# A change to a kernel

A Trainium2 kernel in raw Bass. Each change is traced through the code before it is run; then its result is given, and at the end why.

## The inputs

The reference program's inputs, by name, type and shape:

~~~text
L0_attn_X: float32 [2, 1024, 512]
L0_attn_Wq: float32 [512, 512]
L0_attn_Wk: float32 [512, 128]
L0_attn_Wv: float32 [512, 128]
L0_attn_Wo: float32 [512, 512]
L0_ffn_W: float32 [512, 512]
L0_ffn_bias: float32 [512]
L0_ffn_A: float32 [16, 16, 512]
L0_ffn_Bf: float32 [16, 512, 16]
L0_ffn_coeffs: float32 [16]
L0_ffn_scales: float32 [16]
L1_attn_bv_q: float32 [4, 128]
L1_attn_bv_k: float32 [4, 128]
L1_attn_bv_v: float32 [4, 128]
L1_ffn_router_w: float32 [512, 16]
L1_ffn_router_b: float32 [16]
L1_ffn_router_bias: float32 [16]
L1_ffn_ew1: float32 [16, 512, 128]
L1_ffn_eb1: float32 [16, 128]
L1_ffn_ew2: float32 [16, 512, 128]
L1_ffn_eb2: float32 [16, 128]
L1_ffn_ew3: float32 [16, 128, 512]
L1_ffn_eb3: float32 [16, 512]
L1_ffn_sw1: float32 [512, 256]
L1_ffn_sb1: float32 [256]
L1_ffn_sw2: float32 [512, 256]
L1_ffn_sb2: float32 [256]
L1_ffn_sw3: float32 [256, 512]
L1_ffn_sb3: float32 [512]
~~~

## The kernel

This version passes the check below. Parts that the changes do not touch are left out, as marked.

~~~python
from contextlib import ExitStack
import numpy as np
import concourse.bass as bass
from concourse import mybir
F32 = mybir.dt.float32
F32R = mybir.dt.float32r
ALU = mybir.AluOpType
ACT = mybir.ActivationFunctionType
AX = mybir.AxisListType
P = 128
B, T, D = 2, 1024, 512
NB = B * T // P
TB = T // P
KT = D // P
H, HKV, DH = 32, 8, 16
G = H // HKV
HALF = DH // 2
QK = D + HKV * DH
# ... lines 19 to 25 left out
TILES = (2 * B * T + E * (TL - 1)) // TL
MOST = B * T // TL
# ... lines 28 to 31 left out
CH = 512
NCH = B * T // CH
STACK = 4 * DH
SHIFT_ROW = 96
ROWS = SHIFT_ROW + 2
class Buffers:
    pass
def f32(ap):
    return ap.bitcast(F32)
def semaphores(nc, ctx, phase, names):
    return {name: ctx.enter_context(nc.semaphore(f"{phase}_{name}")) for name in names.split()}
# ... lines 43 to 62 left out
def phase_weights(nc, d, r, w):
    with ExitStack() as ctx:
        sb = lambda n, s, t=F32: ctx.enter_context(nc.sbuf_tensor(n, s, t))
        wqkv = sb("wqkv_raw", [P, KT, QK + HKV * DH])
# ... lines 67 to 76 left out
        s = semaphores(nc, ctx, "w", "x_in qkv_in low_in wl_in const_in kscaled qkv_done hi_done "
# ... lines 78 to 108 left out
        def _(pool):
            nc.gpsimd.memset(r.V[:], 1.0).then_inc(s["ones"], 1)
            pool.wait_ge(s["qkv_in"], 48)
            nc.gpsimd.tensor_scalar(wqkv[:, :, D:QK], wqkv[:, :, D:QK], DH ** -0.5, None, ALU.mult).then_inc(s["kscaled"], 1)
# ... lines 113 to 115 left out
        def _(dve):
# ... lines 117 to 127 left out
            nc.vector.tensor_copy(r.mask_r[:], r.mask[:].rearrange("p (a s) -> p a s", a=1).broadcast_to([P, G, P])).then_inc(s["idr"], 1)
# ... lines 129 to 141 left out
                last.then_inc(s["turned_done"], 1)
            pe.wait_ge(s["bwT_done"], 2)
            pe.wait_ge(s["wl_in"], 16)
            for k in range(KT):
                for h in range(2):
                    nc.tensor.matmul(folded[k][:], am[:, h, k * P:(k + 1) * P], bwT[:, h], start=(h == 0), stop=False,
                                     skip_group_check=True)
                for o in range(KT):
                    last = nc.tensor.matmul(folded[k][:, o * P:(o + 1) * P], wl[:, o, k * P:(k + 1) * P], r.ident[:],
                                            start=False, stop=(o == KT - 1), skip_group_check=True)
                last.then_inc(s["folded_done"], 1)
    return s
def split_matmuls(nc, out, lhs, rhs, k):
    (lh, ll), (rh, rl) = lhs, rhs
    nc.tensor.matmul(out, lh, rh, start=(k == 0), stop=False)
    nc.tensor.matmul(out, lh, rl, start=False, stop=False)
    return nc.tensor.matmul(out, ll, rh, start=False, stop=(k == KT - 1))
def phase_project(nc, d, r, w):
    with ExitStack() as ctx:
        sb = lambda n, s, t=F32: ctx.enter_context(nc.sbuf_tensor(n, s, t))
        wo = sb("wo_raw", [P, KT, D])
        stats = sb("stats", [P, 2, 6])
        moments = sb("moments", [P, 2, 2])
        std = sb("std", [P, 2])
        rstd = sb("rstd", [P, 2])
        xn = sb("xn", [P, 2, D])
        xT_h = [sb(f"xT_h{i}", [P, KT, P], F32R) for i in range(2)]
        xT_l = [sb(f"xT_l{i}", [P, KT, P], F32R) for i in range(2)]
        by_cos = sb("by_cos", [P, QK])
        by_sin = sb("by_sin", [P, QK])
        turned = sb("turned", [P, 2, QK])
        qkT_h = sb("qkT_h", [P, 2, QT, P], F32R)
        qkT_l = sb("qkT_l", [P, 2, QT, P], F32R)
        ps = lambda n: ctx.enter_context(nc.psum_tensor(n, [P, D], F32))
        x_turn = [ps("x_turn0"), ps("x_turn1")]
# ... lines 177 to 183 stand in the diff
        def _(dve):
            def statistics(n, par):
                nc.vector.bn_stats(stats[:, par], r.Y[:, n]).then_inc(s["stats_done"], 1)
            def norm(n, par):
                nc.vector.bn_aggr(moments[:, par], stats[:, par]).then_inc(s["moments_done"], 1)
                dve.wait_ge(s["std_done"], n + 1)
                nc.vector.reciprocal(rstd[:, par:par + 1], std[:, par:par + 1]).then_inc(s["rstd_done"], 1)
                dve.wait_ge(s["rstd_done"], n + 1)
                nc.vector.tensor_scalar(xn[:, par], r.Y[:, n], moments[:, par, 0:1], rstd[:, par:par + 1],
                                        ALU.subtract, ALU.mult).then_inc(s["xn_ready"], 1)
            def low_half(n, par):
                dve.wait_ge(s["xhi_ready"], n + 1)
                nc.vector.tensor_tensor(xT_l[par][:], x_turn[par][:].rearrange("p (k t) -> p k t", k=KT),
                                        f32(xT_h[par][:]), ALU.subtract).then_inc(s["xlo_ready"], 1)
            def rope_products(n):
                for ps_, a, b, ready, done in ((q_ps, 0, D, s["q_done"], s["qmul_done"]), (kv_ps, D, QK, s["kv_done"], s["kmul_done"])):
                    dve.wait_ge(ready, n + 1)
                    if a == 0 and not (isinstance(n, int) and n == 0):
                        dve.wait_ge(s["rot_done"], n * 2)
                    heads = (b - a) // DH
                    src = ps_[:, 0:b - a].rearrange("p (h x c) -> p h x c", x=2, c=HALF)
                    for table, out in ((r.cos, by_cos), (r.sin, by_sin)):
                        fac = table[:, n].rearrange("p (a x c) -> p a x c", a=1, x=2).broadcast_to([P, heads, 2, HALF])
                        last = nc.vector.tensor_tensor(
                            out[:, a:b].rearrange("p (h x c) -> p h x c", x=2, c=HALF), src, fac, ALU.mult)
                    last.then_inc(done, 1)
            def add_linear(n):
                dve.wait_ge(s["lin_done"], n + 1)
                dve.wait_ge(s["bias_added"], n + 1)
                nc.vector.tensor_tensor(r.Y[:, n], lin_ps[:], r.Y[:, n], ALU.add).then_inc(s["lin_added"], 1)
            def low_qk(n, par):
                dve.wait_ge(s["qhi_ready"], n + 1)
                nc.vector.tensor_tensor(qkT_l[:, par, 0:KT], q_turn[:].rearrange("p (k t) -> p k t", k=KT),
                                        f32(qkT_h[:, par, 0:KT]), ALU.subtract)
                nc.vector.tensor_tensor(qkT_l[:, par, KT], k_turn[:, 0:P],
                                        f32(qkT_h[:, par, KT]), ALU.subtract).then_inc(s["qlo_ready"], 1)
# ... lines 220 to 240 left out
        def _(act):
# ... lines 242 to 249 left out
            def keep_v(n):
                act.wait_ge(s["kmul_done"], n + 1)
                nc.scalar.copy(r.V[:, n, :, 0:DH], kv_ps[:, P:2 * P].rearrange("p (h c) -> p h c", c=DH)).then_inc(s["v_read"], 1)
            def high_qk(n, k, par):
                act.wait_ge(s["qk_turned"], n + 1)
                if not (isinstance(n, int) and n < 2):
                    act.wait_ge(stored[par], k * 32)
                nc.scalar.copy(qkT_h[:, par, 0:KT], q_turn[:].rearrange("p (k t) -> p k t", k=KT))
                nc.scalar.copy(qkT_h[:, par, KT], k_turn[:, 0:P]).then_inc(s["qhi_ready"], 1)
            root(0, 0)
            root(1, 1)
            high_half(0, 0)
            def step(n, k, par):
                static = isinstance(n, int)
                if not static or n + 1 < NB:
                    high_half(n + 1, 1 - par)
                if not static or n + 2 < NB:
                    root(n + 2, par)
                keep_v(n)
                if not static or n >= 1:
                    high_qk(n - 1, k if par else k - 1, 1 - par)
                if static and n == 1:
                    act.wait_ge(s["wo_in"], 16)
                    nc.scalar.copy(w.o_h[:], wo[:]).then_inc(s["wo_hi"], 1)
            blocks(act, NB, step)
            high_qk(NB - 1, (NB - 1) // 2, 1)
        @block.gpsimd
        def _(pool):
            def add_bias(n):
                pool.wait_ge(s["xn_ready"], n + 1)
                nc.gpsimd.tensor_tensor(r.Y[:, n], r.Y[:, n], r.bias[:], ALU.add).then_inc(s["bias_added"], 1)
            def rotate(n, par):
                pool.wait_ge(s["kmul_done"], n + 1)
                if not (isinstance(n, int) and n < 2):
                    pool.wait_ge(s["qk_turned"], n - 1)
                c = by_cos[:].rearrange("p (h x c) -> p h x c", x=2, c=HALF)
                sn = by_sin[:].rearrange("p (h x c) -> p h x c", x=2, c=HALF)
# ... lines 287 to 292 stand in the diff
                if not isinstance(n, int) or n + 1 < NB:
                    add_bias(n + 1)
                rotate(n, par)
                if isinstance(n, int) and n in beside:
                    i = beside.index(n)
                    pool.wait_ge(s["wo_hi"], 1)
                    nc.gpsimd.tensor_tensor(w.o_l[:, i], wo[:, i], f32(w.o_h[:, i]), ALU.subtract).then_inc(s["wo_lo"], 1)
            blocks(pool, NB, step)
        @block.tensor
        def _(pe):
            def turn_x(n, par):
                pe.wait_ge(s["xn_ready"], n + 1)
                if not (isinstance(n, int) and n < 2):
                    pe.wait_ge(s["xlo_ready"], n - 1)
                for k in range(KT):
                    last = nc.tensor.transpose(x_turn[par][:, k * P:(k + 1) * P], xn[:, par, k * P:(k + 1) * P], r.ident[:])
                last.then_inc(s["x_turned"], 1)
            def project(n, par):
                first = isinstance(n, int) and n == 0
                pe.wait_ge(s["xlo_ready"], n + 1)
                for out, cols, wh, wlo, free, done in (
                        (q_ps[:], (0, D), w.qkv_h, w.qkv_l, s["qmul_done"], s["q_done"]),
                        (kv_ps[:, 0:2 * P], (D, QK + P), w.qkv_h, w.qkv_l, s["v_read"], s["kv_done"]),
                        (lin_ps[:], (0, D), w.l_h, w.l_l, s["lin_added"], s["lin_done"])):
                    if not first:
                        pe.wait_ge(free, n)
                    for k in range(KT):
                        last = split_matmuls(nc, out, (xT_h[par][:, k], xT_l[par][:, k]),
                                             (wh[:, k, cols[0]:cols[1]], wlo[:, k, cols[0]:cols[1]]), k)
                    last.then_inc(done, 1)
            def turn_qk(n, par):
                pe.wait_ge(s["rot_done"], 2 * n + 2)
                if not (isinstance(n, int) and n == 0):
                    pe.wait_ge(s["qlo_ready"], n)
                for k in range(KT):
                    nc.tensor.transpose(q_turn[:, k * P:(k + 1) * P], turned[:, par, k * P:(k + 1) * P], r.ident[:])
                nc.tensor.transpose(k_turn[:, 0:P], turned[:, par, D:QK], r.ident[:]).then_inc(s["qk_turned"], 1)
            turn_x(0, 0)
            def step(n, k, par):
                static = isinstance(n, int)
                if not static or n + 1 < NB:
                    turn_x(n + 1, 1 - par)
                project(n, par)
                if not static or n >= 1:
                    turn_qk(n - 1, 1 - par)
            blocks(pe, NB, step)
            turn_qk(NB - 1, 1)
        @block.sync
# ... lines 341 to 346 stand in the diff
                                 f32(src[:, par])).then_inc(stored[par], 16)
# ... lines 348 to 354 stand in the diff
    out = []
    for tb in range(TB):
        for sc in range(tb * P // CH + 1):
            w = min((tb + 1) * P - sc * CH, CH)
            heads = 4 if w <= CH // 4 else 2 if w <= CH // 2 else 1
            out += [(tb, sc, h, heads, w) for h in range(0, G, heads)]
    return sorted(out, key=lambda m: m[0] >= CH // P)
def phase_attention(nc, d, r):
    U, M = units(), max_units()
    NU, NM = len(U), len(M)
# ... lines 365 to 371 stand in the diff
    DIAG = [u for u, (tc, sb) in enumerate(U) if sb * P >= tc * CH]
    ND = len(DIAG)
    M_LATE = [m[0] for m in M].index(CH // P)
    LAST0 = CH // P - 1
    COPY_O0 = LAST0 + LAG + 1
    TURN_O0 = COPY_O0 + 1
    COPY_O1 = LAG
    TURN_O1 = COPY_O1 + 1
# ... lines 380 to 387 stand in the diff
        shift = sb_("shift", [P, G * TB])
        shiftT_h = sb_("shiftT_h", [G * TB, P], F32R)
        shiftT_l = sb_("shiftT_l", [G * TB, P], F32R)
        o_sb = sb_("o_sb", [P, 2, CH])
        rden = sb_("rden", [P, CH // P, G])
        s_ps = [ctx.enter_context(nc.psum_tensor(f"s_ps{i}", [P, 2, CH], F32)) for i in range(2)]
# ... lines 394 to 400 stand in the diff
        shift_in = [s["shift_in0"], s["shift_in1"], s["shift_in2"]]
        block = ctx.enter_context(nc.Block())
        def width(u):
            tc, sb = U[u]
            off = max(0, sb * P - tc * CH)
            return tc, sb, off
        @block.sync
# ... lines 408 to 433 stand in the diff
                if not static or g + 1 < NG:
# ... lines 435 to 456 stand in the diff
                    if not (isinstance(g, int) and g < 2):
                        pool.wait_ge(s["pv_done"], (g - 1) * NU)
                    take_v(g + 1, (par + 1) % NBUF)
                for i, u in enumerate(DIAG):
                    tc, sb, off = width(u)
                    pool.wait_ge(s["exped"], 2 * NU * g + 2 * u + 2)
                    pool.sem_inc(s["mask_go"], 1)
                    blk = probs[u % 3][:, :, off:off + P]
                    nc.gpsimd.affine_select(out=blk, in_=blk, compare_op=ALU.is_ge, fill=0.0, base=0,
                                            pattern=[[0, G], [1, P]], channel_multiplier=-1).then_inc(s["masked"], 1)
            blocks(pool, NG, step, 2, 2, NBUF)
        @block.scalar
        def _(act):
            def copy_o(g, tc):
                act.wait_ge(s["pv_done"], NU * g + (LAST0 + 1 if tc == 0 else NU))
                if not (isinstance(g, int) and g == 0):
                    act.wait_ge(s["turned"], 3 * g + tc)
                nc.scalar.copy(o_sb[:, tc], o_ps[:]).then_inc(s["o_read"], 1)
            def step(g, k, par):
                for u in range(NU):
                    tc, sb, off = width(u)
                    if u == COPY_O1 and not (isinstance(g, int) and g == 0):
                        copy_o(g - 1, 1)
                    if u == COPY_O0:
                        copy_o(g, 0)
                    if not (isinstance(g, int) and g == 0 and u < 3):
                        act.wait_ge(s["pv_done"], NU * g + u - 2)
                    for hp in range(2):
                        act.wait_ge(s["scored"], 2 * NU * g + 2 * u + hp + 1)
                        nc.scalar.activation(probs[u % 3][:, 2 * hp:2 * hp + 2, off:], s_ps[hp][:, :, off:],
                                             ACT.Exp).then_inc(s["exped"], 1)
            blocks(act, NG, step, 2, 2, NBUF)
            copy_o(NG - 1, 1)
        def maxima_beside(g, u):
            if u < TAIL:
                later, first, last = 1, share(u) + HEAD, share(u + 1) + HEAD
            else:
                later, first, last = 2, share(u) - share(TAIL), share(u + 1) - share(TAIL)
            if isinstance(g, int) and g + later >= NG:
                return []
            return [(g + later, later, m) for m in range(first, last)]
        @block.vector
        def _(dve):
            def max_unit(g, m):
                tb, sc, h, heads, w = M[m]
                dve.wait_ge(s["m_scored"], NM * g + m + 1)
                nc.vector.tensor_reduce(negmax[:, sc, h:h + heads, tb],
                                        m_ps[m % 2][:, 0:heads * w].rearrange("p (h s) -> p h s", h=heads), AX.X,
                                        ALU.max, negate=True).then_inc(s["m_read"], 1)
            def combine(g):
                dve.wait_ge(s["m_read"], NM * (g + 1))
                out = shift[:].rearrange("p (h n) -> p h n", n=TB)
                nc.vector.tensor_tensor(out[:, :, CH // P:], negmax[:, 0, :, CH // P:], negmax[:, 1, :, CH // P:], ALU.min)
                nc.vector.tensor_copy(out[:, :, 0:CH // P], negmax[:, 0, :, 0:CH // P]).then_inc(s["combined"], 1)
            def take_shift(g, use, sent, before):
                dve.wait_ge(s["turned"], use + 1)
                if not (isinstance(g, int) and g == 0):
                    dve.wait_ge(shift_in[before], 32 * sent)
                nc.vector.tensor_copy(shiftT_h[:], t_ps[0:G * TB, 0:P]).then_inc(s["shift_hi"], 1)
                dve.wait_ge(s["shift_hi"], g + 1)
                nc.vector.tensor_tensor(shiftT_l[:], t_ps[0:G * TB, 0:P], f32(shiftT_h[:]), ALU.subtract).then_inc(s["shift_ready"], 1)
                dve.wait_ge(s["shift_ready"], g + 1)
                dve.sem_inc(s["turned_read"], 1)
            def normalise(g, tc, use, count):
                dve.wait_ge(s["turned"], use + 1)
                o = t_ps[:].rearrange("p (n h c) -> p n h c", h=G, c=2 * DH)
                nc.vector.reciprocal(rden[:], o[:, :, :, DH]).then_inc(s["rden_done"], 1)
                dve.wait_ge(s["rden_done"], count + 1)
                nc.vector.tensor_tensor(
                    r.AN[:, bass.ds(g // HKV * TB + tc * (CH // P), CH // P), bass.ds(g % HKV * (G * DH), G * DH)].rearrange(
# ... lines 527 to 533 stand in the diff
            dve.wait_ge(s["combined"], 1)
            for m in range(HEAD // 2):
                max_unit(1, m)
            take_shift(0, 0, 0, 0)
            for m in range(HEAD // 2, HEAD):
                max_unit(1, m)
            def step(g, k, par):
                static = isinstance(g, int)
                more = not static or g + 1 < NG
                for u in range(NU):
                    if more and u == TAIL:
                        combine(g + 1)
                        dve.wait_ge(s["combined"], g + 2)
                    for gm, later, m in maxima_beside(g, u):
                        max_unit(gm, m)
                    if u == TURN_O1 and not (static and g == 0):
                        normalise(g - 1, 1, 3 * g, 2 * g - 1)
                    if more and u == TURN_SHIFT:
                        take_shift(g + 1, 3 * g + 1, k + 1, par)
                    if u == TURN_O0:
                        normalise(g, 0, 3 * g + 2 if more else 3 * g + 1, 2 * g)
            blocks(dve, NG, step, 2, 2, NBUF)
            normalise(NG - 1, 1, 3 * NG - 1, 2 * NG - 1)
        @block.tensor
        def _(pe):
# ... lines 559 to 574 stand in the diff
                bank = m_ps[m % 2]
                for j in range(heads):
                    last = nc.tensor.matmul(bank[:, j * w:(j + 1) * w], qs[par][0:SHIFT_ROW, h + j, tb * P:(tb + 1) * P],
                                            ks[par][0:SHIFT_ROW, sc * CH:sc * CH + w], start=(j == 0),
                                            stop=(diag >= CH and j == heads - 1), skip_group_check=True)
                if diag < CH:
                    last = nc.tensor.matmul(bank[:, 0:heads * w].rearrange("p (h s) -> p h s", h=heads)[:, :, diag:diag + P],
                                            r.ident_r[:], r.mask_r[:, 0:heads], start=False, stop=True,
                                            skip_group_check=True)
                last.then_inc(s["m_scored"], 1)
            def scores(g, u, hp, par):
                tc, sb, off = width(u)
                if not (isinstance(g, int) and g == 0 and u == 0):
                    pe.wait_ge(s["exped"], 2 * NU * g + 2 * u + hp - 1)
                for j in range(2):
                    h = 2 * hp + j
                    last = nc.tensor.matmul(s_ps[hp][:, j, off:], ks[par][:, sb * P:(sb + 1) * P],
                                            qs[par][:, h, tc * CH + off:(tc + 1) * CH], start=True, stop=True)
                last.then_inc(s["scored"], 1)
            def pv(g, u, par):
                tc, sb, off = width(u)
                pe.wait_ge(s["exped"], 2 * NU * g + 2 * u + 2)
                if u in DIAG:
                    pe.wait_ge(s["masked"], ND * g + DIAG.index(u) + 1)
                if u == 0:
                    pe.wait_ge(s["v_ready"], g + 1)
                if sb == 0 and not (isinstance(g, int) and g == 0 and tc == 0):
                    pe.wait_ge(s["o_read"], 2 * g + tc)
                for h in range(G):
                    last = nc.tensor.matmul(o_ps[2 * DH * h:2 * DH * (h + 1), off:], v[par][:, sb, :],
                                            probs[u % 3][:, h, off:], start=(sb == 0),
                                            stop=(sb == (tc + 1) * CH // P - 1), skip_group_check=True)
                last.then_inc(s["pv_done"], 1)
            def turn_o(g, tc, use):
                pe.wait_ge(s["o_read"], 2 * g + tc + 1)
# ... lines 610 to 613 left out
            def turn_shift(g, use):
                pe.wait_ge(s["combined"], g + 1)
                if not (isinstance(g, int) and g == 0):
                    pe.wait_ge(s["turned_read"], use)
                nc.tensor.transpose(t_ps[0:G * TB, 0:P], shift[:], r.ident[:]).then_inc(s["turned"], 1)
# ... lines 619 to 625 left out
            def step(g, k, par):
# ... lines 627 to 629 left out
                for u in range(NU):
                    beside = [(gm, k + (par + later) // NBUF, (par + later) % NBUF, m)
# ... lines 632 to 645 left out
                    elif not (static and g == 0):
                        pv(g - 1, NU + u - LAG, (par - 1) % NBUF)
# ... lines 648 to 650 left out
            blocks(pe, NG, step, 2, 2, NBUF)
            for u in range(NU - LAG, NU):
                pv(NG - 1, u, (NG - 1) % NBUF)
            turn_o(NG - 1, 1, 3 * NG - 1)
def phase_mix(nc, d, r, w):
    with ExitStack() as ctx:
        sb = lambda n, s, t=F32: ctx.enter_context(nc.sbuf_tensor(n, s, t))
# ... lines 658 to 677 left out
        s = semaphores(nc, ctx, "m", "bv_in summed alpha_done sign_done hard_done unbound bound router_in an_ready a_turned ahi_ready alo_ready mixed added stats_done moments_done "
# ... lines 679 to 682 left out
        def _(sp):
            sp.dma_start(router_w[:], d["router_w"].rearrange("(k p) e -> p k e", p=P)).then_inc(s["router_in"], 16)
            sp.dma_start(router_b[:], d["router_b"].rearrange("(a e) -> a e", a=1).broadcast_to([P, E])).then_inc(s["router_in"], 16)
            for i, src in enumerate((d["bvq"], d["bvk"], d["bvv"])):
# ... lines 687 to 708 left out
        def _(act):
# ... lines 710 to 717 left out
            def high_x(n, par):
# ... lines 719 to 722 left out
                nc.scalar.copy(r.XH[:, :, bass.ds(n * P, P)], tiles(x_turn[par][:])).then_inc(s["xhi_ready"], 1)
# ... lines 724 to 734 left out
        def _(dve):
# ... lines 736 to 744 left out
            def low_x(n, par):
                dve.wait_ge(s["xhi_ready"], 2 * n + 2)
                nc.vector.tensor_tensor(r.XL[:, :, bass.ds(n * P, P)], tiles(x_turn[par][:]), f32(r.XH[:, :, bass.ds(n * P, P)]), ALU.subtract).then_inc(s["xlo_ready"], 1)
# ... lines 748 to 761 left out
            def make_bindings(part):
# ... lines 763 to 768 left out
                elif part == 1:
# ... lines 770 to 775 left out
                elif part == 2:
# ... lines 777 to 845 left out
def phase_bind(nc, d, r):
    U = units()
    NU = len(U)
    DIAG = [u for u, (tc, sb) in enumerate(U) if sb * P >= tc * CH]
# ... lines 850 to 852 left out
    with ExitStack() as ctx:
        sb_ = lambda n, s, t=F32: ctx.enter_context(nc.sbuf_tensor(n, s, t))
        cols = sb_("bind_cols", [P, 2, BH])
        xs = sb_("xs", [P, T])
        vb = [sb_(f"vb{i}", [P, TB, BD]) for i in range(2)]
        qT = [sb_(f"qT{i}", [P, T]) for i in range(2)]
        kT = [sb_(f"kT{i}", [P, T]) for i in range(2)]
# ... lines 860 to 877 left out
        before = sb_("before", [P, P])
# ... lines 879 to 909 left out
        s = semaphores(nc, ctx, "b", "in_done lowered exp_done gates_done g_turned g_hi g_lo biased bias_added iota_done "
                 "ones_done chosen_done ranked chain placed b3_hi b3_lo zeroed table_zero table_clear scattered x_stored turned cols_done xs_ready "
                 "q_ready k_ready v_ready scored gated masked pv_done added mask_go")
        block = ctx.enter_context(nc.Block())
        IN_DONE = 16 * (3 + 2 * BIAS_ROWS // 32)
        def width(u):
            tc, sb = U[u]
# ... lines 917 to 932 left out
        def _(pool):
# ... lines 934 to 939 left out
            def scatter(pair):
                n, choice = pair // 2, pair % 2
                nc.gpsimd.indirect_dma_start(
                    r.slot_token, bass.IndirectOffsetOnAxis(ap=r.address[:, choice, n:n + 1], axis=0),
                    r.token[:, n:n + 1], None).then_inc(s["scattered"], 16)
            def step(g, k, par):
                for u in DIAG:
                    if u == CH // P * (T // CH) and g >= ROUTE_STEP:
# ... lines 948 to 985 left out
        def _(dve):
# ... lines 987 to 991 left out
            def make_qkv(g, par):
# ... lines 993 to 996 left out
                nc.vector.tensor_tensor(vb[par][:], r.AN[:, bass.ds(b * TB, TB), bass.ds(h * BD, BD)],
                                        r.bind[:, 2, bass.ds(h, 1), :].broadcast_to([P, TB, BD]), ALU.mult).then_inc(s["v_ready"], 1)
                if not (isinstance(g, int) and g == 0):
                    dve.wait_ge(s["k_ready"], g)
                nc.vector.tensor_tensor(xs[:], f32(r.XH[:, h, bass.ds(b * T, T)]), f32(r.XL[:, h, bass.ds(b * T, T)]),
                                        ALU.add).then_inc(s["xs_ready"], 1)
                dve.wait_ge(s["xs_ready"], g + 1)
                nc.vector.tensor_scalar(qT[par][:], xs[:], cols[:, 0, bass.ds(h, 1)], None, ALU.mult).then_inc(s["q_ready"], 1)
                nc.vector.tensor_scalar(kT[par][:], xs[:], cols[:, 1, bass.ds(h, 1)], None, ALU.mult).then_inc(s["k_ready"], 1)
# ... lines 1006 to 1090 left out
            def step(g, k, par):
                b, h = g // BH, g % BH
                beside = isinstance(g, int) and g == ROUTE_STEP
                for tc in range(2):
# ... lines 1095 to 1098 left out
                    y = r.Y[:, bass.ds(b * TB + tc * (CH // P), CH // P), bass.ds(h * BD, BD)]
# ... lines 1100 to 1112 left out
        def _(pe):
# ... lines 1114 to 1125 left out
            def pv(g, u, par):
# ... lines 1127 to 1130 left out
                if u == 0:
                    pe.wait_ge(s["v_ready"], g + 1)
# ... lines 1133 to 1182 left out
def phase_sparse(nc, d, r, w):
    NJ = TL // P
    BUF = len(w.e_h)
    with ExitStack() as ctx:
        sb = lambda n, s, t=F32: ctx.enter_context(nc.sbuf_tensor(n, s, t))
# ... lines 1188 to 1203 left out
        s = semaphores(nc, ctx, "t", "table_in w_in0 w_in1 w_in2 rows_in0 rows_in1 rows_in2 stored0 stored1 stored2 now_done "
# ... lines 1205 to 1207 left out
        stored = [s["stored0"], s["stored1"], s["stored2"]]
        block = ctx.enter_context(nc.Block())
        @block.sync
        def _(sp):
            def load(t, par):
                e = sp.value_load(r.tile_expert[0:1, bass.ds(t, 1)], min_val=0, max_val=E - 1)
                for i, src in enumerate((d["ew1"], d["ew2"])):
                    sp.dma_start(raw[par][:, i].rearrange("p (k i) -> p k i", k=KT),
                                 src[bass.ds(e, 1)].rearrange("e (k p) i -> p (e k) i", p=P)).then_inc(w_in[par], 16)
                sp.dma_start(raw[par][:, 2], d["ew3"][bass.ds(e, 1)].rearrange("e p d -> (e p) d")).then_inc(w_in[par], 16)
                with nc.allow_non_contiguous_dma("biases with the hidden units on partitions"):
                    for i, src in enumerate((d["eb1"], d["eb2"])):
                        sp.dma_start(bias[par][:, i:i + 1], src[bass.ds(e, 1)].rearrange("e i -> i e")).then_inc(w_in[par], 16)
            def load_shared(t):
                of = slice((t - TILES) * INTER, (t - TILES + 1) * INTER)
                for i, src in enumerate((d["sw1"][:, of], d["sw2"][:, of])):
# ... lines 1224 to 1226 left out
            def store(t, par):
                sp.wait_ge(s["y_ready"], t + 1)
                sp.dma_start(r.slot_y.rearrange("(p c) d -> p c d", p=P)[:, bass.ds(t * NJ, NJ)], y_out[par][:]).then_inc(stored[par], 16)
# ... lines 1230 to 1246 left out
            for par in range(BUF):
                sp.wait_ge(stored[par], 16 * len(range(par, TILES, BUF)))
        @block.gpsimd
        def _(pool):
            def gather(t, k, par):
# ... lines 1252 to 1254 left out
                nc.gpsimd.tensor_copy(now[par][:], slot_token[:, bass.ds(t * NJ, NJ)]).then_inc(s["now_done"], 1)
                pool.wait_ge(s["now_done"], t + 1)
                pool.sem_inc(s["go"], 1)
                for j in range(NJ):
                    nc.gpsimd.indirect_dma_start(rows[par][:, j], None, r.x_dram, bass.IndirectOffsetOnAxis(
# ... lines 1260 to 1308 left out
        def _(dve):
# ... lines 1310 to 1317 left out
            def take_y(t, k, par):
                dve.wait_ge(s["down_done"], t + 1)
                if not (isinstance(t, int) and t < BUF):
                    dve.wait_ge(stored[par], 16 * k)
# ... lines 1322 to 1341 left out
        def _(pe):
# ... lines 1343 to 1350 left out
            def up(t, par):
# ... lines 1352 to 1355 left out
                for m in range(2):
                    for i in range(KT):
                        of = slice(i * P, (i + 1) * P)
                        for n, (a, b) in enumerate(((w_h, x_h), (w_h, x_l), (w_l, x_h))):
# ... lines 1360 to 1383 left out
def phase_shared(nc, d, r, w):
    AHEAD = 4
    assert 2 * SH * NCH == NB
    with ExitStack() as ctx:
        sb = lambda n, s, t=F32: ctx.enter_context(nc.sbuf_tensor(n, s, t))
# ... lines 1389 to 1400 left out
        s = semaphores(nc, ctx, "e", "b_in up1_done up2_done sil_done hid_done hhi_done "
                 "hlo_done down_done y_added go act_go parts_in0 parts_in1 parts_in2 parts_in3 combined stored")
# ... lines 1403 to 1406 left out
        def _(sp):
# ... lines 1408 to 1411 left out
            for c in range(NCH):
                sp.wait_ge(s["y_added"], NB * (SH - 1) + NJ * (c + 1))
                sp.wait_ge(s["combined"], 2 * NJ * (c + 1))
                sp.dma_start(yv[:, c * NJ:(c + 1) * NJ], r.Y[:, c * NJ:(c + 1) * NJ]).then_inc(s["stored"], 16)
            sp.wait_ge(s["stored"], 16 * NCH)
        @block.gpsimd
        def _(pool):
            def gather_parts(n):
                if n >= AHEAD:
                    pool.wait_ge(s["combined"], 2 * (n - AHEAD + 1))
                for choice in range(2):
                    nc.gpsimd.indirect_dma_start(part[n % AHEAD][:, choice], None, r.slot_y, bass.IndirectOffsetOnAxis(
# ... lines 1424 to 1435 left out
        def _(act):
            act.wait_ge(s["b_in"], 32)
            def step(e, k, par):
                for c in range(NCH):
# ... lines 1440 to 1444 left out
                    nc.scalar.activation(sil[i][:], h1_ps[i][:], ACT.Silu, bias=b1[:, bass.ds(e, 1)]).then_inc(s["sil_done"], 1)
# ... lines 1446 to 1451 left out
        def _(dve):
# ... lines 1453 to 1458 left out
            def combine(n):
                dve.wait_ge(parts_in[n % AHEAD], 32 * (n // AHEAD + 1))
                for choice in range(2):
                    nc.vector.scalar_tensor_tensor(r.Y[:, n], part[n % AHEAD][:, choice], r.value[:, choice, n:n + 1],
                                                   r.Y[:, n], ALU.mult, ALU.add).then_inc(s["combined"], 1)
                    dve.wait_ge(s["combined"], 2 * n + choice + 1)
            def step(e, k, par):
                for c in range(NCH):
# ... lines 1467 to 1471 left out
                    nc.vector.scalar_tensor_tensor(hid[i][:], h2_ps[i][:], b2[:, bass.ds(e, 1)], sil[i][:],
# ... lines 1473 to 1475 left out
                    elif not (isinstance(e, int) and e == 0):
# ... lines 1477 to 1484 left out
        def _(pe):
            def up(e, c, par):
# ... lines 1487 to 1489 left out
                for m, (out, done) in enumerate(((h1_ps[i], s["up1_done"]), (h2_ps[i], s["up2_done"]))):
# ... lines 1491 to 1493 left out
                            (r.XH[:, k, c * CH:(c + 1) * CH], r.XL[:, k, c * CH:(c + 1) * CH]), k)
                    last.then_inc(done, 1)
            def down(q, c, par):
                pe.wait_ge(s["hlo_done"], q + 1)
                i = c % 2
                if not (isinstance(q, int) and q == 0):
                    pe.wait_ge(s["y_added"], NJ * q)
                for j in range(NJ):
                    t = slice(j * P, (j + 1) * P)
                    nc.tensor.matmul(y_ps[j][:], hid_h[i][:, t], w_h[par][:, 2], start=True, stop=False)
                    nc.tensor.matmul(y_ps[j][:], hid_h[i][:, t], w_l[par][:, 2], start=False, stop=False)
                    last = nc.tensor.matmul(y_ps[j][:], hid_l[i][:, t], w_h[par][:, 2], start=False, stop=True)
                last.then_inc(s["down_done"], 1)
            def step(e, k, par):
                for c in range(NCH):
                    up(e, c, par)
                    if c >= 1:
                        down(e * NCH + c - 1, c - 1, par)
                    elif not (isinstance(e, int) and e == 0):
                        down(e * NCH - 1, NCH - 1, 1 - par)
            blocks(pe, SH, step, SH, 0)
            down(SH * NCH - 1, NCH - 1, (SH - 1) % 2)
def program(nc, d):
    r, w = Buffers(), Buffers()
    with ExitStack() as ctx:
        sb = sb_late = lambda n, s, t=F32: ctx.enter_context(nc.sbuf_tensor(n, s, t))
        r.Y = sb("Y", [P, NB, D])
        r.AN = sb("AN", [P, NB, D])
        r.ident = sb("ident", [P, P])
        r.eps = sb("eps", [P, 1])
        w.o_h = sb("wo_h", [P, KT, D], F32R)
        w.o_l = sb("wo_l", [P, KT, D], F32R)
        r.qk_dram = nc.dram_tensor("qk_turned", [2, QK, B * T], F32, kind="Internal").ap()
        with ExitStack() as early:
            sb = lambda n, s, t=F32: early.enter_context(nc.sbuf_tensor(n, s, t))
# ... lines 1529 to 1534 stand in the diff
                r.cos = sb("cos", [P, NB, DH])
                r.sin = sb("sin", [P, NB, DH])
                r.bias = sb("bias", [P, D])
                w.qkv_h = sb("wqkv_h", [P, KT, QK + P], F32R)
                w.qkv_l = sb("wqkv_l", [P, KT, QK + P], F32R)
                w.l_h = sb("wl_h", [P, KT, D], F32R)
                w.l_l = sb("wl_l", [P, KT, D], F32R)
                retire(nc, phase_weights(nc, d, r, w))
                retire(nc, phase_project(nc, d, r, w))
            phase_attention(nc, d, r)
        r.value = sb_late("value", [P, 2, NB])
        r.address = sb_late("address", [P, 2, NB], mybir.dt.int32)
        r.token = sb_late("token", [P, NB], mybir.dt.int32)
        r.tile_expert = sb_late("tile_expert", [1, TILES], mybir.dt.int32)
        r.x_dram = nc.dram_tensor("x1_rows", [B * T, D], F32, kind="Internal").ap()
        r.slot_token = nc.dram_tensor("slot_token", [P * COLS, 1], mybir.dt.int32, kind="Internal").ap()
        r.slot_y = nc.dram_tensor("slot_y", [P * COLS, D], F32, kind="Internal").ap()
        with ExitStack() as late:
            sb = lambda n, s, t=F32: late.enter_context(nc.sbuf_tensor(n, s, t))
            r.XH = sb("x1T_hi", [P, KT, B * T], F32R)
            r.XL = sb("x1T_lo", [P, KT, B * T], F32R)
            with nc.sbuf_tensor("logits", [P, NB, E], F32) as r.LG, nc.sbuf_tensor("bind", [P, 3, BH, BD], F32) as r.bind:
                phase_mix(nc, d, r, w)
                phase_bind(nc, d, r)
            w.e_h = [sb(f"ew_h{i}", [P, 3, D], F32R) for i in range(3)]
            w.e_l = [sb(f"ew_l{i}", [P, 3, D], F32R) for i in range(3)]
            phase_sparse(nc, d, r, w)
            phase_shared(nc, d, r, w)
_SHORT = {
    "L0_attn_X": "X", "L0_attn_Wq": "Wq", "L0_attn_Wk": "Wk", "L0_attn_Wv": "Wv", "L0_attn_Wo": "Wo",
    "L0_ffn_W": "W", "L0_ffn_bias": "bias", "L0_ffn_A": "A", "L0_ffn_Bf": "Bf", "L0_ffn_coeffs": "coeffs",
    "L0_ffn_scales": "scales", "L1_attn_bv_q": "bvq", "L1_attn_bv_k": "bvk", "L1_attn_bv_v": "bvv",
    "L1_ffn_router_w": "router_w", "L1_ffn_router_b": "router_b", "L1_ffn_router_bias": "router_bias",
    "L1_ffn_ew1": "ew1", "L1_ffn_eb1": "eb1", "L1_ffn_ew2": "ew2", "L1_ffn_eb2": "eb2", "L1_ffn_ew3": "ew3",
# ... lines 1569 to 1571 left out
_OUT = ((B, T, D), "float32")
def shape_constants():
    half = np.float32(HALF)
    inv = (np.float32(1.0) / np.float32(10000.0) ** (np.arange(HALF, dtype=np.float32) / half)).astype(np.float32)
    ang = np.arange(T, dtype=np.float32)[:, None] * inv[None, :]
    wide = lambda a: np.ascontiguousarray(
        np.tile(np.concatenate([a, a], 1).reshape(TB, P, DH).transpose(1, 0, 2), (1, B, 1)).astype(np.float32))
# ... lines 1579 to 1585 left out
def kernel(**inputs):
# ... lines 1587 to 1592 left out
    d = {
        short: nc.dram_tensor(f"in_{short}_dram", a.shape, mybir.dt.from_np(a.dtype), kind="ExternalInput").ap()
# ... lines 1595 to 1599 left out
~~~

## The check

Each version is built for the chip and then run in the instruction-level simulator with its race detector on. The run must end, and the outputs must be finite and agree with the reference within bounds. A version can fail by a data race, a semaphore race, a deadlock, NaN or inf, wrong values, a read of memory that it has not written, or a refusal by the build. The simulator fills memory that was never written with NaN and refuses most reads of bytes that still belong to an earlier tile.

## Change 1, to the kernel above

~~~diff
--- before.py
+++ after.py
@@ -177,7 +177,7 @@
         q_ps, kv_ps, lin_ps, q_turn, k_turn = ps("q_ps"), ps("kv_ps"), ps("lin_ps"), ps("q_turn"), ps("k_turn")
         s = semaphores(nc, ctx, "p", "stats_done moments_done std_done rstd_done xn_ready bias_added x_turned xhi_ready "
                  "xlo_ready q_done kv_done lin_done qmul_done kmul_done v_read lin_added rot_done qk_turned "
-                 "qhi_ready qlo_ready stored0 stored1 wo_in wo_hi wo_lo")
+                 "qhi_ready qlo_ready stored0 stored1 wo_in wo_hi wo_lo padded stack_in")
         stored = [s["stored0"], s["stored1"]]
         block = ctx.enter_context(nc.Block())
         @block.vector
@@ -287,6 +287,8 @@
                 o = turned[:, par].rearrange("p (h x c) -> p h x c", x=2, c=HALF)
                 nc.gpsimd.tensor_tensor(o[:, :, 0], c[:, :, 0], sn[:, :, 1], ALU.subtract).then_inc(s["rot_done"], 1)
                 nc.gpsimd.tensor_tensor(o[:, :, 1], c[:, :, 1], sn[:, :, 0], ALU.add).then_inc(s["rot_done"], 1)
+            pad_stacks(nc, r.q_stack0, r.k_stack0, s["padded"])
+            pool.wait_ge(s["padded"], 3)
             add_bias(0)
             beside = (1, 2, NB - 3, NB - 2)
             def step(n, k, par):
@@ -341,6 +343,12 @@
         def _(sp):
             sp.dma_start(wo[:], d["Wo"].rearrange("(k p) n -> p k n", p=P)).then_inc(s["wo_in"], 16)
             def step(n, k, par):
+                if isinstance(n, int) and n == NB - 3:
+                    for i in range(2):
+                        sp.wait_ge(stored[i], 32 * TB // 2)
+                    load_k_stack(sp, r, r.k_stack0, 0, 0, s["stack_in"])
+                    for tc in range(2):
+                        load_q_stack(sp, r, r.q_stack0, 0, 0, tc, s["stack_in"])
                 sp.wait_ge(s["qlo_ready"], n + 1)
                 for half, src in enumerate((qkT_h, qkT_l)):
                     sp.dma_start(r.qk_dram[half].rearrange("(q p) t -> p q t", p=P)[:, :, bass.ds(n * P, P)],
@@ -348,7 +356,21 @@
             blocks(sp, NB, step)
             for par in range(2):
                 sp.wait_ge(stored[par], 32 * NB // 2)
+            sp.wait_ge(s["stack_in"], 12 * 16)
     return s
+def pad_stacks(nc, q_stack, k_stack, padded):
+    nc.gpsimd.memset(f32(k_stack[STACK:SHIFT_ROW]), 0.0).then_inc(padded, 1)
+    nc.gpsimd.memset(f32(k_stack[SHIFT_ROW:ROWS]), 1.0).then_inc(padded, 1)
+    nc.gpsimd.memset(f32(q_stack[STACK:SHIFT_ROW]), 0.0).then_inc(padded, 1)
+def load_q_stack(sp, r, stack, b, kv, tc, loaded):
+    for j, half in enumerate((0, 0, 1, 1)):
+        sp.dma_start(f32(stack[DH * j:DH * j + DH, :, tc * CH:(tc + 1) * CH]),
+                     r.qk_dram[half, bass.ds(kv * (G * DH), G * DH), bass.ds(b * T + tc * CH, CH)].rearrange(
+                         "(h c) t -> c h t", c=DH)).then_inc(loaded, 16)
+def load_k_stack(sp, r, stack, b, kv, loaded):
+    for j, half in enumerate((0, 1, 0, 1)):
+        sp.dma_start(f32(stack[DH * j:DH * j + DH, :]),
+                     r.qk_dram[half, bass.ds(D + kv * DH, DH), bass.ds(b * T, T)]).then_inc(loaded, 16)
 def units():
     return [(tc, sb) for tc in range(T // CH) for sb in range((tc + 1) * CH // P)]
 def max_units():
@@ -365,7 +387,7 @@
     NG = B * HKV
     NBUF = 3
     TAIL = 2
-    columns = [2 * CH - max(0, sb * P - tc * CH) for tc, sb in U]
+    columns = [CH + 2 * P - max(0, sb * P - tc * CH) for tc, sb in U]
     share = lambda u: round(NM * sum(columns[:u]) / sum(columns))
     HEAD = NM - share(TAIL)
     LAG = 2
@@ -380,8 +402,8 @@
     TURN_SHIFT = TURN_O1 + 1
     with ExitStack() as ctx:
         sb_ = lambda n, s, t=F32: ctx.enter_context(nc.sbuf_tensor(n, s, t))
-        qs = [sb_(f"q_stack{i}", [ROWS, G, T], F32R) for i in range(NBUF)]
-        ks = [sb_(f"k_stack{i}", [ROWS, T], F32R) for i in range(NBUF)]
+        qs = [r.q_stack0] + [sb_(f"q_stack{i}", [ROWS, G, T], F32R) for i in range(1, NBUF)]
+        ks = [r.k_stack0] + [sb_(f"k_stack{i}", [ROWS, T], F32R) for i in range(1, NBUF)]
         v = [sb_(f"v_cur{i}", [P, TB, 2 * DH]) for i in range(NBUF)]
         probs = [sb_(f"probs{i}", [P, G, CH]) for i in range(3)]
         negmax = sb_("negmax", [P, 2, G, TB])
@@ -394,7 +416,7 @@
         m_ps = [ctx.enter_context(nc.psum_tensor(f"m_ps{i}", [P, CH], F32)) for i in range(2)]
         o_ps = ctx.enter_context(nc.psum_tensor("o_ps", [P, CH], F32))
         t_ps = ctx.enter_context(nc.psum_tensor("t_ps", [P, CH], F32))
-        s = semaphores(nc, ctx, "a", "q0_padded q_padded k_padded q0_in0 q0_in1 q0_in2 q1_in0 q1_in1 q1_in2 k_in0 k_in1 k_in2 v_ready m_scored m_read combined "
+        s = semaphores(nc, ctx, "a", "padded q0_in0 q0_in1 q0_in2 q1_in0 q1_in1 q1_in2 k_in0 k_in1 k_in2 v_ready m_scored m_read combined "
                  "turned turned_read shift_hi shift_ready shift_in0 shift_in1 shift_in2 scored exped masked pv_done o_read "
                  "rden_done mask_go")
         q0_in, q1_in, k_in = [s["q0_in0"], s["q0_in1"], s["q0_in2"]], [s["q1_in0"], s["q1_in1"], s["q1_in2"]], [s["k_in0"], s["k_in1"], s["k_in2"]]
@@ -408,26 +430,21 @@
         def _(sp):
             def place(g):
                 return (g // HKV, g % HKV)
-            def load_q(g, k, par, tc):
+            def load_q(g, par, tc):
                 b, kv = place(g)
-                for j, half in enumerate((0, 0, 1, 1)):
-                    sp.dma_start(f32(qs[par][DH * j:DH * j + DH, :, tc * CH:(tc + 1) * CH]),
-                                 r.qk_dram[half, bass.ds(kv * (G * DH), G * DH), bass.ds(b * T + tc * CH, CH)].rearrange(
-                                     "(h c) t -> c h t", c=DH)).then_inc((q0_in, q1_in)[tc][par], 16)
-            def load_k(g, k, par):
+                load_q_stack(sp, r, qs[par], b, kv, tc, (q0_in, q1_in)[tc][par])
+            def load_k(g, par):
                 b, kv = place(g)
-                for j, half in enumerate((0, 1, 0, 1)):
-                    sp.dma_start(f32(ks[par][DH * j:DH * j + DH, :]),
-                                 r.qk_dram[half, bass.ds(D + kv * DH, DH), bass.ds(b * T, T)]).then_inc(k_in[par], 16)
+                load_k_stack(sp, r, ks[par], b, kv, k_in[par])
             def send_shift(g, par):
                 sp.wait_ge(s["shift_ready"], g + 1)
                 for j, src in enumerate((shiftT_h, shiftT_l)):
                     sp.dma_start(f32(qs[par][SHIFT_ROW + j:SHIFT_ROW + j + 1]).rearrange("a h (n t) -> a (h n) t", t=P),
                                  f32(src[:])).then_inc(shift_in[par], 16)
-            for g in range(NBUF):
-                load_k(g, 0, g)
-                load_q(g, 0, g, 0)
-                load_q(g, 0, g, 1)
+            for g in range(1, NBUF):
+                load_k(g, g)
+                load_q(g, g, 0)
+                load_q(g, g, 1)
             send_shift(0, 0)
             def step(g, k, par):
                 static = isinstance(g, int)
@@ -435,22 +452,18 @@
                     send_shift(g + 1, (par + 1) % NBUF)
                 if not static or g + NBUF < NG:
                     sp.wait_ge(s["scored"], 2 * NU * g + 2 * (LAST0 + 1))
-                    load_q(g + NBUF, k, par, 0)
+                    load_q(g + NBUF, par, 0)
                     sp.wait_ge(s["scored"], 2 * NU * (g + 1))
-                    load_k(g + NBUF, k, par)
-                    load_q(g + NBUF, k, par, 1)
+                    load_k(g + NBUF, par)
+                    load_q(g + NBUF, par, 1)
             blocks(sp, NG, step, 2, 5, NBUF)
         @block.gpsimd
         def _(pool):
-            for i in range(NBUF):
-                nc.gpsimd.memset(f32(ks[i][64:96]), 0.0).then_inc(s["k_padded"], 1)
-                nc.gpsimd.memset(f32(ks[i][SHIFT_ROW:ROWS]), 1.0).then_inc(s["k_padded"], 1)
-                if i >= 1:
-                    nc.gpsimd.memset(f32(qs[i][64:96]), 0.0).then_inc(s["q_padded"], 1)
+            for i in range(1, NBUF):
+                pad_stacks(nc, qs[i], ks[i], s["padded"])
             def take_v(g, par):
                 nc.gpsimd.tensor_copy(v[par][:], r.V[:, bass.ds(g // HKV * TB, TB), g % HKV]).then_inc(s["v_ready"], 1)
-            pool.wait_ge(s["k_padded"], 2 * NBUF)
-            pool.wait_ge(s["q_padded"], NBUF - 1)
+            pool.wait_ge(s["padded"], 3 * (NBUF - 1))
             take_v(0, 0)
             def step(g, k, par):
                 if not isinstance(g, int) or g + 1 < NG:
@@ -527,7 +540,6 @@
                         "p n (h c) -> p n h c", c=DH),
                     o[:, :, :, 0:DH], rden[:].rearrange("p n (h a) -> p n h a", a=1).broadcast_to([P, CH // P, G, DH]),
                     ALU.mult).then_inc(s["turned_read"], 1)
-            nc.vector.memset(f32(qs[0][64:96]), 0.0).then_inc(s["q0_padded"], 1)
             for m in range(NM):
                 max_unit(0, m)
             combine(0)
@@ -559,16 +571,14 @@
             def max_scores(g, k, par, m):
                 tb, sc, h, heads, w = M[m]
                 if m == 0:
-                    if isinstance(g, int) and g == 0:
-                        pe.wait_ge(s["q0_padded"], 1)
-                    elif isinstance(g, int) and g < NBUF:
-                        pe.wait_ge(s["q_padded"], g)
-                    if isinstance(g, int) and g < NBUF:
-                        pe.wait_ge(s["k_padded"], 2 * (g + 1))
-                    pe.wait_ge(k_in[par], 64 * (k + 1))
-                    pe.wait_ge(q0_in[par], 64 * (k + 1))
-                if m == M_LATE:
-                    pe.wait_ge(q1_in[par], 64 * (k + 1))
+                    if isinstance(g, int) and 0 < g < NBUF:
+                        pe.wait_ge(s["padded"], 3 * g)
+                loads = k if par == 0 else k + 1
+                if m == 0 and not (isinstance(g, int) and g == 0):
+                    pe.wait_ge(k_in[par], 64 * loads)
+                    pe.wait_ge(q0_in[par], 64 * loads)
+                if m == M_LATE and not (isinstance(g, int) and g == 0):
+                    pe.wait_ge(q1_in[par], 64 * loads)
                 if not (isinstance(g, int) and g == 0 and m < 2):
                     pe.wait_ge(s["m_read"], NM * g + m - 1)
                 diag = tb * P - sc * CH
@@ -1529,6 +1539,8 @@
             r.mask_r = sb("mask_r", [P, G, P], F32R)
             r.ident_r = sb("ident_r", [P, P], F32R)
             r.V = sb("V", [P, NB, HKV, 2 * DH])
+            r.q_stack0 = sb("q_stack0", [ROWS, G, T], F32R)
+            r.k_stack0 = sb("k_stack0", [ROWS, T], F32R)
             with ExitStack() as first:
                 sb = lambda n, s, t=F32: first.enter_context(nc.sbuf_tensor(n, s, t))
                 r.mask = sb("mask", [P, P])
~~~

### Trace

1. The diff, hunk by hunk.
 - Project semaphores gain `padded` and `stack_in`.
 - Pool prologue: `pad_stacks` on `r.q_stack0`/`r.k_stack0`, then wait `padded` 3.
 - Sync step at n == NB-3: waits on `stored[0/1]`, then twelve DMAs from `qk_dram` into the stacks.
 - End of sync: wait `stack_in` 192. Three new helper functions.
 - `columns` goes from 1024-off to 768-off.
 - Attention `qs[0]`, `ks[0]` become `r.` tensors, and three padding semaphores become one.
 - Sync prologue loads only g = 1, 2, and the helper signatures lose k.
 - Pool pads i = 1, 2. DVE loses its memset of `qs[0]`.
 - `max_scores` waits are recounted.
 - `program` allocates the two stacks in `early`.

2. Is n = 13 a Python int on sync? The body of `blocks` is left out. The pool's `beside = (1, 2, NB - 3, NB - 2)` needs static 13 and 14 through the same default call `blocks(pool, NB, step)`, because the final `wo_lo` pieces come from there. `blocks(sp, NB, step)` uses the same defaults, so 13 is static there too.

3. Does `stored[i] >= 32 * TB // 2` mean that blocks 0..7 have landed? The value is 128. Each block adds 2×16 to its parity, so 128 is four blocks: 0,2,4,6 and 1,3,5,7. Sync has already issued blocks 8..12 by then. Could their partial increments fill the count? The Trainium skill's DMA page warns of exactly this for DMAs that share one semaphore. `high_qk` for block n (n ≥ 2) does `act.wait_ge(stored[par], k * 32)` first, and store n waits `qlo_ready >= n + 1`, which follows `qhi_ready`. So block 8 (k=4) is stored only after stored[0] ≥ 128, and block 9 only after stored[1] ≥ 128. When block 12 is issued stored[0] is at least 192; at block 11 stored[1] is at least 160. Later increments therefore cannot stand in for earlier ones.

4. Do the loads touch bytes being stored? The loads have b = 0 and read token columns 0..1023. Stores that may be in flight (11, 12, then 13..15) write columns 1408 and up. K rows are 512..527 and Q rows 0..63, over the full 0..1023 width, all written by blocks 0..7. The bytes are disjoint from the in-flight stores and were written before the read.

5. Can the new waits block sync? They need only stores already issued, and nothing in them needs store 13. No cycle forms. `stack_in` receives 4 (K) + 4×2 (Q) = 12 increments of 16, or 192, which equals `12 * 16`; every load has landed at the wait.

6. Padding against loading in project. Memsets write K partitions 64..95 and 96..97, and Q 64..95. DMAs write partitions 16j..16j+15 for j = 0..3, so 0..63. There is no overlap. The Q rows 96 and 97 stay unwritten until `send_shift(0, 0)`. The maxima read `[0:SHIFT_ROW]`, thus never those rows. `scores` reads all 98; its wait on `shift_in` lies in lines left out, and `send_shift` is unchanged. The memsets use fp32 views with starts 64 and 96, as legal operands on Pool in SBUF. The three increments are waited for as 3 before `add_bias(0)`.

7. Attention g = 0 now has no wait on padding or loads. What orders PE's first matmul behind them? The phase boundary must. The bodies of `retire` and the Block exit are left out, but `take_v(0, 0)` on Pool reads `r.V`, written by ScalarE's `keep_v` in project, with no attention semaphore in between. PE similarly reads `r.ident_r` and `r.mask_r`. The boundary is thus a cross-engine one, and sync reaches it only after `stack_in` 192.

8. Load counts.
 - par 1 and 2: prologue load gives 64 with k=0, `loads = k + 1` = 1.
 - g = 3, par 0, k = 1: sync step 0 issues `load_k(3, 0)`, the first increment on `k_in[0]`, reaching 64; `loads = k` = 1.
 - g = 6, k = 2: 128 from steps 0 and 3; wait 128.
 - g = 15, par 0, k = 5: loads for 3,6,9,12,15 give 320; wait 320.
 
 g = 0 is skipped for both m == 0 and M_LATE. `par` is a Python int, as it indexes lists, so the conditional is resolved while building. Overwriting slot 0 for g = 3 still waits `scored` of group 0.

9. Attention padding counts. Pool issues three memsets for i=1 and three for i=2. PE waits 3 for g=1 and 6 for g=2, and Pool waits `3 * (NBUF - 1)` = 6. The removed `q0_padded`, `q_padded` and `k_padded` have no wait left in the printed code. The order within one slot's three memsets does not matter, because the wait is on whole threes on one engine's queue. For g ≥ 3 the rows persist, since loads touch only 0..63.

10. New `columns`. U has 12 units; `max_units` gives 11 + 16 + 11 = 38. The new sum is 9216-1536 = 7680; the first two are 768+640 = 1408. share(2) = round(6.97) = 7, HEAD = 31. The old value was 38·1920/10752 = 6.79, also 7. New shares are 4,7,10,11,15,19,23,27,30,34,36,38; old were 4,7,10,12,15,19,23,26,30,33,36,38. The ranges for u<2 end at 7+31 = 38 and for u≥2 at 31, so every maximum is made once before `combine` at TAIL. M_LATE = 11 for g+2 still falls in u=5 (m 8..11 gives 8,9,10,11 starting at share 15 to 19).

11. Could the shifted counts deadlock PE and DVE over two `m_ps` banks? DVE in step u does its maxima and then `normalise`/`take_shift`. PE uses the same `maxima_beside`, though its placement is in lines left out. Only u = 3, 7, 9 and their successors change, by one unit each. `TURN_O1` is 3, `TURN_SHIFT` 4, `TURN_O0` = LAST0+LAG+2 = 7. Both sides move together and no unit count becomes zero, so the per-u ordering that joins them does not change. Nothing printed makes a cycle.

12. Space in project, since 20,480 bytes per partition now live earlier.
 - Outer: 32768 + 32768 + 512 + 4 + 8192 + 8192 = 82,436.
 - Early: 2048 + 512 + 16384 + 16384 + 4096 = 39,424.
 - First: 512 + 1024 + 1024 + 2048 + 12288 + 12288 + 8192 + 8192 = 45,568.
 - Phase: 8192 (wo) + 80 (small ones) + 4096 (xn) + 8192 (xT) + 5120 (products) + 5120 (turned) + 10240 (qkT, with QT = 5) = 41,040.
 
 The total is 208,468. The skill's SBUF page gives 224 KiB less 16 KiB, about 208 KiB. Spare is about 4,400, more than small alignment padding takes. It fits, narrowly.

13. Space in weights: 167,428 plus `wqkv_raw` 12,288 is 179,716, leaving about 33,100 for the tensors of lines 67 to 76, which are left out. The total cannot be formed. Attention's total is unchanged, the stacks having only moved, and the names `q_stack0`/`k_stack0` remain unique through `range(1, NBUF)`.

14. Weighing. No race, miscounted wait or unwritten read is found. The riskiest new access is the read of `qk_dram` batch 0 while later stores fly; it is closed by `act.wait_ge(stored[par], k * 32)` together with the wait for 128. The remaining doubt is the unseen space of the weights phase. The forecast is that the version passes.

Verdict before the run: it passes the check (chance of passing: 87 in 100).

### Result

The version passed the check.

## Why change 1 passed

A near version failed with a data race:

~~~text
RaceCondition: Serialization hazard (Pool instruction with Q7 core 0 writing SBUF partitions 64-79 then Pool instruction with Q7 core 4 writing SBUF partitions 64-79): the earlier instruction is Pool instruction #11 and engine Pool is only synchronized with Pool instructions through #8 when the current instruction issues; two Q7 cores both reading, or both writing, the same 16 SBUF partitions at the same time can corrupt data and hang the Pool engine (seen on trn2 hardware). Make the Pool engine wait for the earlier instruction's completion before it issues the current one.
Earlier instruction:
[cut]
~~~

From that version to this one:

~~~diff
--- before.py
+++ after.py
@@ -289,4 +289,5 @@
                 nc.gpsimd.tensor_tensor(o[:, :, 1], c[:, :, 1], sn[:, :, 0], ALU.add).then_inc(s["rot_done"], 1)
             pad_stacks(nc, r.q_stack0, r.k_stack0, s["padded"])
+            pool.wait_ge(s["padded"], 3)
             add_bias(0)
             beside = (1, 2, NB - 3, NB - 2)
~~~

The change puts `pad_stacks` at the head of Pool's project stream. Its third memset, `q_stack[STACK:SHIFT_ROW]`, starts at partition 64. By the settled rule, Pool cores are counted from the operand's start partition, so core 0 writes 64-79. The next Pool compute instruction, `add_bias(0)`, writes `r.Y[:, n]` from partition 0, where core 4 owns 64-79. These are different bytes, but two Q7 cores are writing the same 16 partitions.

`add_bias` waits only for `xn_ready`, which DVE raises and which says nothing about the memsets. What keeps them apart is `pool.wait_ge(s["padded"], 3)`, which waits for all three.

The near version lacks only that line. Its message names core 0 and then core 4 writing 64-79, with Pool synchronized through #8 and the earlier instruction #11. Those are likely the last memset and the `r.Y` add, since the message is cut before naming them. The rule comes from the message. The GPSIMD page adds that consecutive Pool instructions are no barrier between cores.

Among themselves the three memsets start at 64, 96 and 64, so core 0 meets core 0 on 64-79. In attention, `pool.wait_ge(s["padded"], 3 * (NBUF - 1))` stands before `take_v(0, 0)`. The passing kernel had its `k_padded` and `q_padded` waits there.

The trace in hindsight. The forecast was right. What is missing is the Pool hazard: step 6 records the increments as "waited for as 3 before `add_bias(0)`" and step 9 the wait for 6, but neither asks which cores write partitions 64-79. Step 14 then ranks the `qk_dram` read as riskiest; its closure by the `stored` waits recounts correctly (128 is four blocks per parity). The shares of step 10 and the 208,468 bytes of step 12 recount too. Steps 2, 7, 11, 12 (`QT = 5`) and 13 lean on left-out lines. The pass settles the weights-phase space, the phase boundary and the PE/DVE order as far as build and simulator go; a chip was not run.

To carry over. When partial-partition Pool memsets are moved in front of other Pool work, count the Q7 cores from each operand's start partition. Where two different cores write the same 16 partitions, look for a Pool wait that covers the earlier instruction's completion, or a Pool drain, even if the bytes are disjoint.
